# A change to a kernel

A Trainium2 kernel in raw Bass. Each change is traced through the code before it is run; then its result is given, and at the end why.

## The inputs

The reference program's inputs, by name, type and shape:

~~~text
x: float32 [8, 112, 256]
ctx_1024: float32 [8, 375, 256]
g_xattn: float32 [2]
g_ffn: float32 [2]
L0_xattn_Wq: float32 [256, 256]
L0_xattn_Wkv: float32 [256, 512]
L0_xattn_Wp: float32 [256, 256]
L0_xattn_bp: float32 [256]
L0_xattn_ln_g: float32 [16]
L0_xattn_ln_b: float32 [16]
L0_ffn_weight: float32 [256, 256]
L0_ffn_aux_weight1: float32 [256, 256]
L0_ffn_aux_weight2: float32 [256, 256]
L0_ffn_bias: float32 [256]
L1_xattn_Wq1: float32 [256, 512]
L1_xattn_Wk1: float32 [256, 512]
L1_xattn_Wv1: float32 [256, 512]
L1_xattn_Wk2: float32 [256, 512]
L1_xattn_Wv2: float32 [256, 512]
L1_xattn_Wo: float32 [512, 256]
L1_xattn_bo: float32 [256]
L1_ffn_gate_w: float32 [8, 256]
L1_ffn_gate_up_proj: float32 [8, 2048, 256]
L1_ffn_down_proj: float32 [8, 256, 1024]
~~~

## The kernel

This version passes the check below. Parts that the changes do not touch are left out, as marked.

~~~python
import itertools
import numpy as np
import concourse.bass as bass
from concourse import mybir
from contextlib import ExitStack
F = mybir.dt.float32
FR = mybir.dt.float32r
I32 = mybir.dt.int32
U32 = mybir.dt.uint32
ALU = mybir.AluOpType
ACT = mybir.ActivationFunctionType
AX = mybir.AxisListType
NB, NQ, NC, D = 8, 112, 375, 256
H0, H1 = 16, 8
NT = NB * NQ
NE, NI = 8, 1024
KT1 = [(0, 112), (112, 125), (237, 125), (362, 125)]
EPS = 1e-5
LAST, FAR, ZERO_ROWS = 2 * NT, 3 * NT, 4608
ROW = D + 2
class Order:
    def __init__(self):
        self.entries, self.ordinal, self.total = [], {}, {}
    def put(self, stage, *i):
        self.total[stage] = self.total.get(stage, 0) + 1
        self.ordinal[(stage, *i)] = self.total[stage]
        self.entries.append((stage, *i))
    def n(self, stage, *i):
        return self.ordinal[(stage, *i)]
class Engine:
    def __init__(self, eng):
        self.eng, self.met = eng, [{}]
    def wait_ge(self, sem, value):
        if self.met[-1].get(sem.name, 0) < value:
            self.eng.wait_ge(sem, value)
            self.met[-1][sem.name] = value
def matmul3(e, out, a, b, start, stop):
    (ah, al), (bh, bl) = a, b
    e.matmul(out, ah, bh, start=start, stop=False)
    e.matmul(out, ah, bl, start=False, stop=False)
    return e.matmul(out, al, bh, start=False, stop=stop)
def f_(ap):
    return ap.bitcast(F)
NPAIR = NB * H1 // 2
LAST_A = 2 * NB - 1
SPLIT_FROM = 2
PAIRED = [(n, f) for n in range(NB, 2 * NB) for f in range(H1 // 2)]
NQUAD = NB * H0 // 4
BANK_USERS = ("xt", "kp", "v", "spk", "spq", "qt2", "ff0", "ff1", "ff2", "k1", "q1", "v1", "obT", "awT", "wo", "f2",
              "rt0", "rt4", "rb")
def emptied_by(stage, *i):
    other = {"rb": "rbc", "obT": "aw", "awT": "aT", "rt0": "rt1", "rt4": "rt5"}
    if stage in ("wo", "f2"):
        return "res", i[0] % NB, 2 if stage == "f2" else 1 if i[0] < NB else 3
    if stage in ("kp", "v"):
        return {"kp": "kq", "v": "vc"}[stage], i[0], i[1]
    return (other.get(stage, stage + "c"), *i)
QUAD = ((-0.75, "S0"), (1.22, "max0"), (3.39, "qt2"), (3.89, "qt2c"), (7.55, "st"), (8.87, "ex"), (10.69, "V0"))
FIRST = ((-30, "stats0", 0), (-29.76, "rs0", 0), (-29, "wq"), (-24.69, "norm", 0, 0), (-25, "gain"),
         (-20, "kp", 0, 1, 0), (-18.3, "kp", 0, 1, 1), (-17, "kq", 0, 1), (-16.4, "xt", 0, 0), (-16.2, "xtc", 0, 0),
         (-16, "kp", 0, 0, 0), (-15.6, "kss", 0, 1), (-14.5, "kp", 0, 0, 1), (-13.2, "kq", 0, 0), (-12, "kss", 0, 0),
         (-11.23, "v", 0, 0, 0), (-10.63, "v", 0, 0, 1), (-9.73, "vc", 0, 0), (-9.63, "v", 0, 1, 0),
         (-9.23, "vc", 0, 1), (-6.27, "ksc", 0, 1), (-6.72, "spk", 0, 0), (-5.24, "spkc", 0, 0),
         (-5.67, "spk", 0, 1), (-4.15, "spkc", 0, 1), (-3.5, "ksc", 0, 0), (-3.09, "qaff", 0), (-2.7, "spk", 0, 2),
# ... lines 65 to 70 left out
PREP = ((-36, "cs"), (-32.63, "norm", 0), (-32.44, "kp", 1, 0), (-32.74, "xt", 0), (-30.56, "xtc", 0),
# ... lines 72 to 75 left out
VALUES = ((-14.52, "v", 1, 0), (-13.63, "vc", 1), (-0.92, "v", 0, 0), (2.34, "v", 0, 1), (3.43, "vc", 0))
# ... lines 77 to 80 left out
PAIR = ((0.42, "S"), (3.2, "sc"), (9.43, "T"), (12.38, "V"))
PAIR_LAST = ((-1.71, "S"), (4.7, "T"), (9.69, "V"))
# ... lines 83 to 93 left out
TAIL_LAST = ((1.58, "rv"), (4.84, "rb"), (6.92, "rbc"), (8.1, "aT"), (9.72, "wo"), (10.67, "res", 3),
             (12.58, "stats", 3), (13.49, "norm", 3), (14.22, "xt", 3), (14.2, "xtc", 3), (15.77, "rt0"),
             (18.07, "rt1"), (19.41, "rt2"), (19.96, "rt3"), (22.21, "rt4"), (24.61, "rt5"))
SPLIT = ((4.0, 0), (4.74, 1), (6.9, 2), (15.65, 3), (15.74, 4), (21.52, 5))
WARM = {("kp", 0, 1, 0): 36, ("spk", 0, 0): 26, ("spk", 0, 2): 24, ("xt", NB - 1, 3): 18, ("rt4", NB - 1): 26, ("xin", 0): 56}
def attention_order():
    order, timed = Order(), []
    TQ, TP, TL = 5.5, 6.4, 4.4
    T1 = TQ * NQUAD + 4
    def at(time, *entry):
        timed.append((time, len(timed), entry))
    for d, stage, *i in FIRST:
        at(d, stage, *i)
    for b in range(1, NB):
        at(-11 + 0.3 * b, "stats0", b)
    for b in range(NB):
        t = 4 * TQ * b
        for d, stage, *i in (PREP if b >= 2 else ()) + (VALUES if b >= 1 else ()) + TAIL0:
            at(t + d, stage, b, *i)
    for k, stage in enumerate(("ff0", "ff0c", "ff1", "ff1c", "ff2", "ff2c")):
        at((9.5, 11.7, 16.5, 19.7, 21.5, 24.7)[k], stage)
    for q in range(NQUAD):
        for d, stage in QUAD:
            at(TQ * q + d, stage, q)
    pair_at = [T1 + TP * p if p < NPAIR - 4 else T1 + TP * (NPAIR - 4) + TL * (p - NPAIR + 4) for p in range(NPAIR)]
    for b in range(NB):
        for d, stage, *i in PREP1 if b else FIRST1:
            at(pair_at[4 * max(b - 1, 0)] + d, stage, b, *i)
    for p, (n, f) in enumerate(PAIRED):
        last = n == 2 * NB - 1
        for d, stage in PAIR_LAST if last else PAIR:
            at(pair_at[p] + d, stage, n, f)
        if f == H1 // 2 - 1:
            for d, stage, *i in TAIL_LAST if last else TAIL1:
                at(pair_at[p] + d, stage, n if stage in ("rv", "rb", "rbc", "aT", "wo") else n - NB, *i)
    at(T1 + 5, "rconst")
    at(6, "wkv", 0)
    at(27, "wkv", 1)
    at(140, "w2", 0)
    at(150, "w2", 1)
    for d, c in SPLIT:
        at(pair_at[NPAIR - 4] + d, "split", 0, c)
    for _, _, entry in sorted(timed):
        order.put(*entry)
    return order
# ... lines 139 to 185 left out
def build(nc, A, out):
    ctx = ExitStack()
    with ctx:
        def sb(name, shape, dt=F):
            return ctx.enter_context(nc.sbuf_tensor(name, shape, dt))
        sems = {}
        def s(name):
            if name not in sems:
                sems[name] = ctx.enter_context(nc.semaphore("s_" + name))
            return sems[name]
        def overlay(size, *groups):
            made = {}
            for group in groups:
                with ExitStack() as own:
                    for name, n, dt in group:
                        made[name] = own.enter_context(nc.sbuf_tensor(name, [128, n], dt))
            sb(groups[0][0][0] + "_all", [128, size])
            return made
        ps = ctx.enter_context(nc.psum_tensor("ps", [128, 8, 512], F))
        ident = sb("ident", [128, 128])
        X = sb("X", [NQ, NB, D])
        XN = sb("XN", [NQ, NB, ROW])
        st = sb("st", [NQ, NB, 6])
# ... lines 209 to 215 left out
        B = overlay(30720,
# ... lines 217 to 226 left out
        def tile(name, *shape):
            a = B[name][0:shape[0], :]
            if len(shape) == 3:
                a = a.rearrange("p (a b) -> p a b", a=shape[1])
            if len(shape) == 4:
                a = a.rearrange("p (a b c) -> p a b c", a=shape[1], b=shape[2])
            return a
        CT, ZT = tile("CT", 128, 2, 3000), tile("ZT", 128, 4 * ROW)
        KT = [tile(f"KT{i}", 128, 4, 376) for i in range(2)]
        QA, QB = ([tile(f"{n}{i}", 128, 448) for i in range(2)] for n in ("QA", "QB"))
        KN = [tile(f"KN{i}", 125, 4, 512) for i in range(2)]
        kraw = tile("kraw", 125, 2, 512)
        V0 = [tile(f"V0{i}", 125, 3, 512) for i in range(2)]
        KK = [tile(f"KK{i}", 128, 8, 488) for i in range(2)]
        QL = [tile(f"QL{i}", 128, 2, 4, NQ) for i in range(2)]
        VV = [tile(f"VV{i}", 125, 4, 512) for i in range(2)]
        W1 = {n: tile(n, 128, 2, 512) for n in w1n}
        WO = tile("WO", 128, 4, 256)
        WR, WL = [B[f"WR{i}"] for i in range(3)], [B[f"WL{i}"] for i in range(3)]
        WH = [B[f"WH{i}"] for i in range(2)]
        WS, XGf = overlay(3584, [("WS", 3584, F)], [("XGf", 3584, FR)]).values()
        XTf, XTo = overlay(1792, [("XT", 1792, F)], [("XTo", 1536, FR)]).values()
        XT = XTf[:, :].rearrange("p (a b) -> p a b", a=2)
        def cols(o, a, b):
            return WS[:, o:o + a * b].rearrange("p (a b) -> p a b", a=a)
        Wq0, Wkv, Wp = cols(0, 2, 256), cols(512, 2, 512), cols(1536, 2, 256)
        FW = [cols(2048 + 512 * i, 2, 256) for i in range(3)]
        GW = sb("GW", [128, 2, NE])
        bias = sb("bias", [NQ, 3, D])
        PF = sb("P", [128, 5120])
        P = PF[0:NQ, 0:2048].rearrange("p (a b) -> p a b", a=4)
        PT = PF[:, 2048:4736].rearrange("p (a b) -> p a b", a=6)
        PQ = PF[0:125, 1088:5120].rearrange("p (a b) -> p a b", a=3)
# ... lines 260 to 270 left out
        FT, FC = (S2[:, o:o + 512].rearrange("p (a b) -> p a b", a=2) for o in (2048, 2560))
        tt = sb("tt", [NQ, 2, D])
        G, Bt = (S2[0:NQ, i * 256:(i + 1) * 256] for i in range(2))
        CS = [tile(f"CS{i}", 128, 2, 2, 376) for i in range(2)]
# ... lines 275 to 277 left out
        R = {n: sb("r_" + n, [NQ, NB, NE]) for n in ("p", "e1", "o1", "e2", "o2", "p2", "m", "t", "u")}
# ... lines 279 to 289 left out
        EX = sb("EX", [128, NE, 3, 2])
# ... lines 291 to 297 left out
        xs = nc.dram_tensor("xs", [NE * NT, ROW], F).ap()
        ys = nc.dram_tensor("ys", [ZERO_ROWS + NE * 3 * 128, D], F).ap()
        def weight(x, t_):
            return EX[:, x, t_, 0:1]
        def result_rows(x, t_):
            return bass.IndirectOffsetOnAxis(ap=rows_i[:, x, t_:t_ + 1], axis=0)
        def scatter(e, rows, src):
            return e.indirect_dma_start(ys, rows, src, None)
        PTf = PF[:, 1536:5120]
        HS = PTf[:, 0:1024]
        SG, H32 = (PTf[:, o:o + 1024].rearrange("p (a b) -> p a b", a=2) for o in (1024, 2048))
        HT = HTf[:, 0:3072].rearrange("p (j v n) -> p j v n", j=3, v=2)
        HTo = (HTf[:, 3072:4096], XTo[:, 0:1024])
        XGT = XGf[:, 0:2048].rearrange("p (j v n) -> p j v n", j=2, v=2)
        XGTo = XTo[:, 1024:1536].rearrange("p (v n) -> p v n", v=2)
        YSo = PTf[:, 3072:3328]
        YS = cols(2048, 4, 256)
        XG = PF[:, 0:1280].rearrange("p (a b) -> p a b", a=5)
# ... lines 316 to 325 left out
        def bank(*entry):
            return 5 + bank_use[entry][0]
        def bank_sem(*entry):
            return s(f"bank{bank_use[entry][0]}")
        def emptied(*entries):
            values = {}
            for entry in entries:
                k, n = bank_use[entry]
                values[k] = max(values.get(k, 0), n)
            return [(s(f"bank{k}"), v) for k, v in values.items()]
        PAIRS = [(0, 1), (2, 3), (4, 7)]
# ... lines 337 to 340 left out
        def pair_done(*entry):
            u = pair_use[entry]
            return s(f"pair{u % 3}"), u // 3 + 1
        def pair(n, f):
            return (n - NB) * (H1 // 2) + f
        def scores_of(n):
            return pair(n, H1 // 2)
        def first_layer_left(w, b):
            w.wait_ge(s("st"), 4 * (NB - 1 + b))
            w.wait_ge(s("av0"), 4 * (NB - 1 + b))
        def split_done(x, c):
            return s("wl"), 6 * x + c + 1
        ONES_SET, PS_SET, ZT_SET, KV_SET, Q_SET, G_SET = 2, 5, 4, 11, 17, 19
        ID_SET, MH_SET, V0_SET, KN1_SET, PAD_SET = 2, 3, 8, 10, 12
        def heads(tile_):
            return tile_.rearrange("p (h d) -> p h d", d=32)
        def keep_warm(e, w, *entry):
            w.wait_ge(s("pool0"), ID_SET)
            for _ in range(WARM.get(entry, 0)):
                e.transpose(ps[:, 0, 0:128], ident[:, :], ident[:, :])
        def context0(e, to, b, j, cs):
            off = j * 125
            for k in range(2):
                if b < SPLIT_FROM:
                    t = e.matmul(to, CT[:, k, b * NC + off:b * NC + off + 125], Wkv[:, k, cs], start=(k == 0),
                                 stop=(k == 1))
                else:
                    t = matmul3(e, to, [CS[b % 2][:, v, k, off:off + 125] for v in range(2)],
                                [W_[:, k, cs] for W_ in Wkvs], k == 0, k == 1)
            return t
        def tensor_attention(e, w):
            def take(*entry):
                k, n = bank_use[entry]
                if n > 1:
                    w.wait_ge(s(f"bank{k}"), n - 1)
                return 5 + k
            for stage, *i in order.entries:
# ... lines 378 to 387 left out
                elif stage == "kp":
# ... lines 389 to 393 left out
                    else:
                        w.wait_ge(s("ws"), 1)
                        w.wait_ge(s("cs"), context_split("cs", b))
                    if (p, z) == (0, 1):
                        w.wait_ge(s("dve0"), Q_SET)
# ... lines 399 to 407 left out
                elif stage == "v":
                    b, p, z = i
                    bk = bank(stage, b, p, 0) if z else take(stage, b, p, 0)
                    if b >= SPLIT_FROM:
                        w.wait_ge(s("ws"), 2)
                        w.wait_ge(s("cs"), context_split("cs", b))
                    t = context0(e, ps[0:125, bk, z * 256:(z + 1) * 256], b, 2 if p else z, slice(256, 512))
                    if z or p:
# ... lines 416 to 426 left out
                elif stage == "spq":
                    b, = i
                    bk = take(stage, b)
                    w.wait_ge(s("qaff"), 3 * (b + 1))
                    for g in range(4):
                        t = e.transpose(ps[:, bk, g * NQ:(g + 1) * NQ], KN[b % 2][0:NQ, 3, g * 128:(g + 1) * 128],
                                        ident[0:NQ, 0:NQ])
                    t.then_inc(s("spq"), 1)
                elif stage == "S0":
                    q, = i
                    b, k = divmod(q, 4)
                    if q >= 2:
                        w.wait_ge(s("ex"), q - 1)
                    if k == 0:
                        for sem_, v in emptied(*(("spk", b, j) for j in range(3)), ("spq", b)):
                            w.wait_ge(sem_, v)
                    for g in range(4):
                        rows = slice(32 * g, 32 * g + 32)
                        t = e.matmul(ps[0:NQ, g, 0:NC], QA[b % 2][rows, k * NQ:(k + 1) * NQ], KT[b % 2][rows, k, 0:NC],
                                     start=True, stop=True, tile_position=(32 * g, 0))
                    t.then_inc(s("sc0"), 1)
                elif stage == "qt2":
                    q, = i
                    b, k = divmod(q, 4)
                    bk = take(stage, q)
                    w.wait_ge(s("smax"), q + 1)
                    e.transpose(ps[:, bk, 0:NQ], KN[b % 2][0:NQ, 3, k * 128:(k + 1) * 128],
                                ident[0:NQ, 0:NQ]).then_inc(s("qt2"), 1)
                elif stage == "st":
                    q, = i
                    b, k = divmod(q, 4)
                    w.wait_ge(s("dve0"), PS_SET)
                    w.wait_ge(s("smax"), min(q + 2, NQUAD))
                    for sem_, v in emptied(("qt2", q)):
                        w.wait_ge(sem_, v)
                    for j, g in itertools.product(range(3), range(4)):
                        rows = slice(32 * g, 32 * g + 32)
                        t = e.matmul(ps[0:125, g, j * NQ:(j + 1) * NQ], KT[b % 2][rows, k, j * 125:(j + 1) * 125],
                                     QB[b % 2][rows, k * NQ:(k + 1) * NQ], start=True, stop=True,
                                     tile_position=(32 * g, 0))
                    t.then_inc(s("st"), 1)
                elif stage == "V0":
                    q, = i
                    b, k = divmod(q, 4)
                    w.wait_ge(s("ex"), q + 1)
                    if k == 0:
                        if b:
                            w.wait_ge(s("ob"), b)
                        for sem_, v in emptied(("v", b, 0, 0), ("v", b, 1, 0)):
                            w.wait_ge(sem_, v)
                    for j in range(3):
                        for g in range(4):
                            o = (4 * k + g) * 32
                            t = e.matmul(ps[32 * g:32 * g + 32, 4, k * NQ:(k + 1) * NQ], V0[b % 2][:, j, o:o + 32],
                                         PQ[:, q % 3, (3 * g + j) * NQ:(3 * g + j + 1) * NQ],
                                         start=(j == 0), stop=(j == 2), tile_position=(0, 32 * g))
# ... lines 483 to 511 left out
                elif stage == "k1":
# ... lines 513 to 515 left out
                    w.wait_ge(s("ws"), 4)
                    w.wait_ge(s("cs"), context_split("cs1", b))
                    for k in range(2):
                        matmul3(e, ps[:, bk, NQ:488], [W_[:, k, f * 128:(f + 1) * 128] for W_ in W2s[0]],
# ... lines 520 to 537 left out
                elif stage == "v1":
# ... lines 539 to 542 left out
                    else:
                        w.wait_ge(s("ws"), 4)
                        w.wait_ge(s("cs"), context_split("cs1", b))
                    off = (j - 1) * 125
                    for k in range(2):
# ... lines 548 to 553 left out
                    t.then_inc(s("v1"), 1)
                elif stage == "S":
                    n, f = i
                    b, p = n - NB, pair(n, f)
                    buf = b % 2
                    if p == 0:
                        w.wait_ge(s("smax"), NQUAD)
                        w.wait_ge(s("ex"), NQUAD)
                    else:
                        w.wait_ge(s("prob"), 2 * p)
                    for sem_, v in emptied(("k1", b, f), ("q1", b)):
                        w.wait_ge(sem_, v)
                    for k, (qv, kv) in enumerate(((0, 0), (0, 1), (1, 0))):
                        for z in range(2):
                            rows = slice(64 * z, 64 * z + 64)
                            t = e.matmul(ps[0:NQ, z, 0:488], QL[buf][rows, qv, f, :], KK[buf][rows, 2 * f + kv, :],
                                         start=(k == 0), stop=(k == 2), tile_position=(64 * z, 0))
# ... lines 571 to 754 left out
        def counts(e, w):
            return [count_of(e, w, x) for x in range(NE + 1)]
        def count_of(e, w, x):
            w.wait_ge(s("cnt"), 1)
            return e.value_load(cnt[0:1, x:x + 1], min_val=0, max_val=NT)
        def pairs_out(w, x):
            before = [pair_use[q] for q in moe.entries[:moe.entries.index(("over", x))] if q in pair_use]
            for k in range(3):
                w.wait_ge(s(f"pair{k}"), 1 + max(u // 3 for u in before if u % 3 == k))
        def sent_before(w, x, k):
            if k:
                w.wait_ge(s(f"far_y{x}"), 16 * k)
            else:
                w.wait_ge(s("last_y"), 16)
                w.wait_ge(s("far_done"), x)
        def skipped(e, sem, before, by):
            with e.Else():
                if before:
                    e.wait_ge(sem, before)
                e.sem_inc(sem, by)
# ... lines 775 to 799 left out
        def vector_start(e, w):
            e.memset(KN[0], 0.0).then_inc(s("dve0"), 1)
            w.wait_ge(s("dve0"), 1)
            e.memset(KN[0][:, 0:3, :].rearrange("p t (h d) -> p (t h) d", d=32)[:, :, 16:17], 1.0).then_inc(s("dve0"), 1)
            e.memset(ps[:, 5:8, :], 0.0).then_inc(s("dve0"), 1)
            e.memset(ZT, 0.0).then_inc(s("dve0"), 1)
            e.memset(ps[:, 2:4, :], 0.0).then_inc(s("dve0"), 1)
            centre_weights(e, w, Wkv, "in_Wkv", PS_SET)
        def centre_weights(e, w, W, what, at):
            w.wait_ge(s(what), 16)
            for k in range(2):
                h = W[:, k, 0:256].rearrange("p (h d) -> p h d", d=16)
                e.tensor_reduce(S2[:, 960:976], h, AX.X, ALU.add).then_inc(s("dve0"), 1)
                w.wait_ge(s("dve0"), at + 1)
                e.tensor_scalar(S2[:, 976:992], S2[:, 960:976], 1.0 / 16, None, ALU.mult).then_inc(s("dve0"), 1)
                w.wait_ge(s("dve0"), at + 2)
                e.tensor_tensor(h, h, S2[:, 976:992].unsqueeze(2).to_broadcast([128, 16, 16]),
                                ALU.subtract).then_inc(s("dve0"), 1)
                at += 3
            w.wait_ge(s("dve0"), at)
        def vector_attention(e, w):
            for stage, *i in order.entries:
                if stage == "stats0":
                    b, = i
                    w.wait_ge(s("in_x" if b >= 2 else "in_x0"), 16)
                    e.bn_stats(st[:, b, :], X[:, b, :]).then_inc(s("stats0"), 1)
                    w.wait_ge(s("stats0"), 2 * b + 1)
                    e.bn_aggr(mv[:, b, :], st[:, b, :]).then_inc(s("stats0"), 1)
                elif stage == "wq":
                    centre_weights(e, w, Wq0, "in_Wq", KV_SET)
# ... lines 830 to 835 left out
                elif stage in ("cs", "cs1"):
# ... lines 837 to 839 left out
                    e.tensor_tensor(buf[:, 1, :, 0:NC], CT[:, :, i[0] * NC:(i[0] + 1) * NC], f_(buf[:, 0, :, 0:NC]),
                                    ALU.subtract).then_inc(s("cs"), 1)
                elif stage in ("wkv", "w2"):
                    W, high, low, n = weights_split(stage, *i)
                    w.wait_ge(s("wsa"), n)
                    e.tensor_tensor(low, W, f_(high), ALU.subtract).then_inc(s("ws"), 1)
                elif stage == "stats":
                    b, r = i
                    k = 2 * o_("stats", b, r)
                    w.wait_ge(s("radd"), radd_value(b, r))
                    e.bn_stats(st[:, b, :], X[:, b, :]).then_inc(s("stats"), 1)
                    w.wait_ge(s("stats"), k - 1)
                    e.bn_aggr(mv[:, b, :], st[:, b, :]).then_inc(s("stats"), 1)
                elif stage == "norm":
                    b, r = i
# ... lines 855 to 868 left out
                elif stage == "ksc":
# ... lines 870 to 872 left out
                    if b >= 2:
                        for j in (0, 1) if p else (2,):
                            w.wait_ge(s("spk"), o_("spk", b - 2, j))
                        if p == 0:
                            w.wait_ge(s("qt2"), 4 * (b - 1))
                    out_ = KN[b % 2].rearrange("p t (h d) -> p (t h) d", d=32)[:, 32 - 32 * p:64 - 32 * p, 0:16]
                    e.tensor_tensor(out_, kraw[:, p, :].rearrange("p (h d) -> p h d", d=16),
                                    sr[:, p, :].unsqueeze(2).to_broadcast([125, 32, 16]), ALU.mult).then_inc(s("ksc"), 1)
                elif stage == "spkc" and i[1] != 2:
                    keys_copy(e, w, *i)
                elif stage == "max0":
                    q, = i
                    b, k = divmod(q, 4)
                    w.wait_ge(s("sc0"), q + 1)
                    e.tensor_reduce(heads(KN[b % 2][0:NQ, 3, :])[:, 4 * k:4 * k + 4, 16], ps[0:NQ, 0:4, 0:NC], AX.X,
                                    ALU.max, negate=True).then_inc(s("smax"), 1)
                elif stage == "k1c":
                    b, f = i
                    buf, bk = b % 2, bank("k1", b, f)
                    if b < 2 and f == 0:
                        first_layer_left(w, b)
# ... lines 894 to 975 left out
        def context_split(stage, b):
            return b - SPLIT_FROM + 1 if stage == "cs" else NB - SPLIT_FROM + b + 1
        def weights_split(stage, k):
            if stage == "wkv":
                cs = slice(256 * k, 256 * k + 256)
                return Wkv[:, :, cs], Wkvs[0][:, :, cs], Wkvs[1][:, :, cs], k + 1
            return W1["Wv2" if k else "Wk2"], *W2s[k], k + 3
        radd_order = [(x[1], x[2] if x[0] == "res" else 2) for x in order.entries
                      if x[0] == "radd" or x[0] == "res" and x[2] != 2]
        def radd_value(b, r):
            return radd_order.index((b, r)) + 1
        def keys_copy(e, w, b, j):
            w.wait_ge(s("spk"), o_("spk", b, j))
            if b >= 2:
                w.wait_ge(s("sc0"), 4 * (b - 1))
                w.wait_ge(s("st"), 4 * (b - 1))
            dst = KT[b % 2][:, :, j * 125:(j + 1) * 125]
            src = ps[:, bank("spk", b, j), 0:500].rearrange("p (g n) -> p g n", g=4)
            if j == 2:
                t = e.activation(dst, src, ACT.Copy)
            else:
                t = e.tensor_copy(dst, src)
            t.then_inc(bank_sem("spk", b, j), 1)
        def pt_copy(e, w, n, f, z):
# ... lines 1000 to 1004 left out
            else:
                w.wait_ge(s("av0"), NQUAD)
            dst, src = PT[0:125, 2 * (p % 3) + z, 0:wd], ps[0:125, 2 + z, 0:wd]
            if z == 0:
# ... lines 1009 to 1011 left out
        def vector_route(e, w, stage, b):
# ... lines 1013 to 1015 left out
            if stage == "rt1":
                bk = bank("rt0", b)
                w.wait_ge(s("rt0"), b + 1)
                e.tensor_reduce(q["mx"], ps[0:NQ, bk, 0:8], AX.X, ALU.max).then_inc(s("rmax"), 1)
                w.wait_ge(s("rmax"), b + 1)
                e.tensor_scalar(r["t"], ps[0:NQ, bk, 0:8], q["mx"], None, ALU.subtract).then_inc(bank_sem("rt0", b), 1)
            elif stage == "rt2":
                w.wait_ge(s("rexp"), b + 1)
                e.tensor_reduce(q["z"], r["u"], AX.X, ALU.add).then_inc(s("rchain"), 1)
                w.wait_ge(s("rchain"), c + 1)
                e.reciprocal(q["d"], q["z"]).then_inc(s("rchain"), 1)
# ... lines 1027 to 1044 left out
            else:
# ... lines 1046 to 1056 left out
                for oh, s_, i_ in ((r["o1"], q["a"], i1), (r["o2"], q["b"], i2)):
                    w.wait_ge(s("rchain"), at)
                    e.tensor_tensor(r["t"], r["u"], oh, ALU.mult).then_inc(s("rchain"), 1)
                    w.wait_ge(s("rchain"), at + 1)
                    e.tensor_reduce(s_, r["t"], AX.X, ALU.add).then_inc(s("rchain"), 1)
                    w.wait_ge(s("rchain"), at + 2)
                    e.tensor_copy(i_[:, b:b + 1], s_).then_inc(s("rchain"), 1)
                    at += 3
        def first_of(e, w, at, src, v, eq, mx, oh):
            w.wait_ge(s("rchain"), at)
            e.tensor_reduce(v, src, AX.X, ALU.max).then_inc(s("rchain"), 1)
            w.wait_ge(s("rchain"), at + 1)
            e.scalar_tensor_tensor(eq, src, v, dec[:, :], ALU.is_equal, ALU.mult).then_inc(s("rchain"), 1)
            w.wait_ge(s("rchain"), at + 2)
            e.tensor_reduce(mx, eq, AX.X, ALU.max).then_inc(s("rchain"), 1)
            w.wait_ge(s("rchain"), at + 3)
            e.tensor_scalar(oh, eq, mx, None, ALU.is_equal).then_inc(s("rchain"), 1)
        def vector_experts(e, w):
# ... lines 1075 to 1079 left out
            e.tensor_copy(cnt[:, 0:NE], R["t"][:, 0, :]).then_inc(s("cnt0"), 1)
            e.tensor_reduce(r1["d"][:, 0:1], R["t"][:, 0, :], AX.X, ALU.max).then_inc(s("cnt0"), 1)
            w.wait_ge(s("cnt0"), 3)
            e.tensor_copy(cnt[:, NE:NE + 1], r1["d"][:, 0:1]).then_inc(s("cnt"), 1)
# ... lines 1084 to 1148 left out
        def vector_tile(e, w, k):
            pe, act, dve = s("tile_pe"), s("tile_act"), s("tile_dve")
            w.wait_ge(act, 6 * k + 1)
            e.tensor_tensor(XGTo[:, 1, :], ps[:, 5, 0:256], f_(XGTo[:, 0, :]), ALU.subtract).then_inc(dve, 1)
            for q in range(2):
                w.wait_ge(pe, 6 * k + 2 + q)
                w.wait_ge(act, 6 * k + 2 + q)
                e.tensor_tensor(HS[:, q * 512:(q + 1) * 512], SG[:, q, :], ps[:, 2 * q + 1, :], ALU.mult).then_inc(dve, 1)
            for q, bk in ((0, 4), (1, 7)):
                o = slice(q * 512, (q + 1) * 512)
                w.wait_ge(act, 6 * k + 4 + q)
                e.tensor_tensor(HTo[1][:, o], ps[:, bk, :], f_(HTo[0][:, o]), ALU.subtract).then_inc(dve, 1)
        def split_low(e, w, x, c):
            cs = slice(c * 1024, (c + 1) * 1024)
            w.wait_ge(s("wh"), 6 * x + c + 1)
            e.tensor_tensor(WL[x % 3][:, cs], WR[x % 3][:, cs], f_(WH[x % 2][:, cs]),
                            ALU.subtract).then_inc(s("wl"), 1)
        def add_by_choice(e, w, src, sem, done):
            for k in range(4):
                c, bs = k // 2, slice(4 * (k % 2), 4 * (k % 2) + 4)
                w.wait_ge(s(sem.format(k)), 16 if "{" in sem else 64)
                if c:
                    w.wait_ge(s(done), k - 1)
                e.tensor_tensor(X[:, bs, :], X[:, bs, :], src[:, c, bs, :], ALU.add).then_inc(s(done), 1)
        def vector_combine(e, w):
            for k in range(4):
                bs = slice(2 * k, 2 * k + 2)
                w.wait_ge(s("comb"), 3 + k // 2)
                w.wait_ge(s(f"in_l{k}"), 16)
                e.tensor_tensor(X[:, bs, :], X[:, bs, :], Y7[:, bs, :], ALU.add).then_inc(s("last"), 1)
        def scalar_start(e, w):
            e.dma_start(CT[:, :, 0:375], A["ctxT"].rearrange("(k p) n -> p k n", p=128)[:, :, 0:375]).then_inc(s("in_ct0"), 16)
            e.dma_start(Wq0[:, :, :], A["L0_xattn_Wq"].rearrange("(k p) n -> p k n", p=128)).then_inc(s("in_Wq"), 16)
            e.dma_start(G, A["lng16"].partition_broadcast(NQ)).then_inc(s("in_g"), 16)
            e.dma_start(Bt, A["lnb16"].partition_broadcast(NQ)).then_inc(s("in_bt"), 16)
            e.dma_start(gt[:, 0:2], A["g_xattn"].partition_broadcast(128)).then_inc(s("in_gx"), 16)
            e.dma_start(gt[:, 2:4], A["g_ffn"].partition_broadcast(128)).then_inc(s("in_gf"), 16)
            w.wait_ge(s("in_gx"), 16)
            w.wait_ge(s("in_gf"), 16)
            e.activation(tg[:, :], gt[:, :], ACT.Tanh).then_inc(s("act0"), 1)
        def scalar_attention(e, w):
            for stage, *i in order.entries:
# ... lines 1191 to 1199 left out
                elif stage in ("cs", "cs1"):
# ... lines 1201 to 1209 left out
                    elif stage == "cs1":
                        for f in range(4):
                            w.wait_ge(s("k1"), o_("k1", b - 2, f))
                            w.wait_ge(s("v1"), o_("v1", b - 2, f))
                    e.activation(buf[:, 0, :, 0:NC], CT[:, :, b * NC:(b + 1) * NC], ACT.Copy).then_inc(s("csa"), 1)
                elif stage in ("wkv", "w2"):
                    k, = i
# ... lines 1217 to 1244 left out
                elif stage == "spkc" and i[1] == 2:
                    keys_copy(e, w, *i)
                elif stage == "spqc":
                    b, = i
                    w.wait_ge(s("spq"), b + 1)
                    if b >= 2:
                        w.wait_ge(s("sc0"), 4 * (b - 1))
                    e.activation(QA[b % 2], ps[:, bank("spq", b), 0:448], ACT.Copy).then_inc(bank_sem("spq", b), 1)
                elif stage == "qt2c":
                    q, = i
                    b, k = divmod(q, 4)
                    w.wait_ge(s("qt2"), q + 1)
                    if b >= 2:
                        w.wait_ge(s("st"), 4 * (b - 1))
                    e.activation(QB[b % 2][:, k * NQ:(k + 1) * NQ], ps[:, bank("qt2", q), 0:NQ],
                                 ACT.Copy).then_inc(bank_sem("qt2", q), 1)
                elif stage == "ex":
                    q, = i
                    w.wait_ge(s("st"), q + 1)
                    if q >= 3:
                        w.wait_ge(s("av0"), q - 2)
                    e.activation(PQ[:, q % 3, :].rearrange("p (g n) -> p g n", g=4), ps[0:125, 0:4, 0:3 * NQ],
                                 ACT.Exp).then_inc(s("ex"), 1)
                elif stage in ("ff0c", "ff1c", "ff2c"):
                    src = stage[:3]
                    dst = {"ff0": FT, "ff1": FC, "ff2": FW[0]}[src]
                    w.wait_ge(s(src), 1)
                    w.wait_ge(s("dve0"), Q_SET)
                    e.activation(dst, ps[:, bank(src), :].rearrange("p (a b) -> p a b", a=2),
# ... lines 1274 to 1304 left out
                elif stage == "S":
# ... lines 1306 to 1308 left out
                    elif p == 1:
                        w.wait_ge(s("av0"), NQUAD)
                    for z in range(2):
                        k = 2 * (p % 2) + z
# ... lines 1313 to 1345 left out
                elif stage == "rt1":
                    b, = i
                    for sem_, v in emptied(("rt0", b)):
                        w.wait_ge(sem_, v)
                    e.activation(R["u"][:, b, :], R["t"][:, b, :], ACT.Exp).then_inc(s("rexp"), 1)
        def scalar_experts(e, w):
            w.wait_ge(s("rstd"), 2 * order.total["stats"])
# ... lines 1353 to 1356 left out
            for stage, *i in moe.entries:
# ... lines 1358 to 1397 left out
                elif stage == "far":
                    with e.If(count[NE] > 384):
                        w.met.append(dict(w.met[-1]))
                        for x in range(NE):
                            with e.If(count[x] > 384):
# ... lines 1403 to 1405 left out
                                for c in range(6):
                                    cs = slice(c * 1024, (c + 1) * 1024)
                                    e.activation(WH[0][:, cs], WR[0][:, cs], ACT.Copy).then_inc(s("far_wh"), 1)
                                for k in range(4):
                                    sent_before(w, x, k)
# ... lines 1411 to 1419 left out
        def scalar_tile(e, w, k, x):
            pe, act = s("tile_pe"), s("tile_act")
            w.wait_ge(pe, 6 * k + 1)
            e.activation(XGTo[:, 0, :], ps[:, 5, 0:256], ACT.Copy).then_inc(act, 1)
            for q in range(2):
                w.wait_ge(pe, 6 * k + 2 + q)
                e.activation(SG[:, q, :], ps[:, 2 * q, :], ACT.Silu).then_inc(act, 1)
            for q, bk in ((0, 4), (1, 7)):
                w.wait_ge(pe, 6 * k + 4 + q)
                e.activation(HTo[0][:, q * 512:(q + 1) * 512], ps[:, bk, :], ACT.Copy).then_inc(act, 1)
            w.wait_ge(pe, 6 * k + 6)
            e.activation(YSo, ps[:, 6, 0:256], ACT.Copy, scale=weight(x, 2)).then_inc(act, 1)
        def split_high(e, w, x, c):
            cs = slice(c * 1024, (c + 1) * 1024)
            w.wait_ge(s(f"wg{x % 3}{c // 2}"), 16 * (x // 3 + 1))
            if x >= 2:
                w.wait_ge(s("down"), 8 * (x - 1))
            e.activation(WH[x % 2][:, cs], WR[x % 3][:, cs], ACT.Copy).then_inc(s("wh"), 1)
        def pool_start(e, w):
            e.memset(ident[:, :], 0.0).then_inc(s("pool0"), 1)
# ... lines 1440 to 1444 left out
            for k in range(2):
                e.memset(V0[k], 0.0).then_inc(s("pool0"), 1)
                w.wait_ge(s("pool0"), 5 + 2 * k)
                e.memset(V0[k].rearrange("p b (h d) -> p (b h) d", d=32)[:, :, 16:17], 1.0).then_inc(s("pool0"), 1)
            e.memset(KN[1], 0.0).then_inc(s("pool0"), 1)
            w.wait_ge(s("pool0"), 9)
            e.memset(KN[1][:, 0:3, :].rearrange("p t (h d) -> p (t h) d", d=32)[:, :, 16:17], 1.0).then_inc(s("pool0"), 1)
            for k in range(2):
                e.tensor_copy(CS[k][:, :, :, NC:NC + 1], mhalf[:, 0:4].rearrange("p (v k n) -> p v k n", v=2, k=2)).then_inc(
                    s("pool0"), 1)
        def pool_attention(e, w):
            for stage, *i in order.entries:
# ... lines 1457 to 1490 left out
                elif stage == "rconst":
# ... lines 1492 to 1502 left out
                    e.affine_select(out=tri[:, :], in_=ones[:, :], compare_op=ALU.is_ge, fill=0.0, base=-1,
                                    pattern=[[1, NQ]], channel_multiplier=-1).then_inc(s("rconst"), 1)
                    w.wait_ge(s("av0"), NQUAD)
                    w.wait_ge(s("kp"), order.total["kq"])
                    w.wait_ge(s("v"), order.total["vc"])
# ... lines 1508 to 1609 left out
            def pk(name):
                return A[name].rearrange("(k p) n -> p k n", p=128)
# ... lines 1612 to 1623 left out
            for n in w1n:
                e.dma_start(W1[n], pk("L1_xattn_" + n)).then_inc(s("in_" + n), 16)
            e.dma_start(WO, pk("L1_xattn_Wo")).then_inc(s("in_WO"), 16)
            e.dma_start(GW[:, :, :], pk("gate_wT")).then_inc(s("in_GW"), 16)
        def sync_attention(e, w):
            w.wait_ge(s("dve0"), ZT_SET)
            w.wait_ge(s("sc0"), 8)
            dz = xs.rearrange("(p r) d -> p (r d)", p=128)
            for k in range(14):
                e.dma_start(dz[:, k * 4 * ROW:(k + 1) * 4 * ROW], ZT).then_inc(s("zero"), 16)
            for k in range(ZERO_ROWS // 512):
                e.dma_start(ys[512 * k:512 * (k + 1), :].rearrange("(p r) d -> p (r d)", p=128),
                            ZT[:, 0:4 * D]).then_inc(s("zero"), 16)
# ... lines 1637 to 1705 left out
        def results(at):
            return ys[at:at + NT, :].rearrange("(q b) d -> q b d", b=NB)
        def by_choice(e, dst, at, sem):
            for k in range(4):
                c, bs = k // 2, slice(4 * (k % 2), 4 * (k % 2) + 4)
                e.dma_start(dst[:, c, bs, :], results(at + c * NT)[:, bs, :]).then_inc(s(sem.format(k)), 16)
        def sync_combine(e, w):
            for k in range(4):
                w.wait_ge(s(f"y{k}"), 16 * (NE // 2))
            w.wait_ge(s("last_y"), 16)
            for k in range(4):
                bs = slice(2 * k, 2 * k + 2)
                e.dma_start(Y7[:, bs, :], results(1 + LAST)[:, bs, :]).then_inc(s(f"in_l{k}"), 16)
            for k in range(4):
                bs = slice(2 * k, 2 * k + 2)
                w.wait_ge(s("last"), k + 1)
                e.dma_start(out[bs].rearrange("b q d -> q b d"), X[:, bs, :]).then_inc(s("out"), 16)
            w.wait_ge(s("out"), 16 * 4)
        block = ctx.enter_context(nc.Block())
        @block.sync
        def _(e):
            w = Engine(e)
            sync_start(e, w)
            sync_attention(e, w)
            sync_experts(e, w)
            sync_combine(e, w)
        @block.gpsimd
        def _(e):
            w = Engine(e)
            pool_start(e, w)
            pool_attention(e, w)
            pool_experts(e, w)
        @block.scalar
        def _(e):
            w = Engine(e)
            scalar_start(e, w)
            scalar_attention(e, w)
            scalar_experts(e, w)
        @block.vector
        def _(e):
            w = Engine(e)
            vector_start(e, w)
            vector_attention(e, w)
            vector_experts(e, w)
            vector_combine(e, w)
        @block.tensor
        def _(e):
            w = Engine(e)
            tensor_attention(e, w)
            tensor_experts(e, w)
def kernel(**inputs):
# ... lines 1757 to 1762 left out
    host["lng16"] = np.tile(a["L0_xattn_ln_g"], 16)
    host["lnb16"] = np.tile(a["L0_xattn_ln_b"], 16)
# ... lines 1765 to 1769 left out
    for name, v in host.items():
        v = np.ascontiguousarray(v)
        arrays[f"in_{name}"] = v
        args[name] = nc.dram_tensor(f"in_{name}", v.shape, mybir.dt.from_np(v.dtype), kind="ExternalInput").ap()
    out = nc.dram_tensor("out_0", (NB, NQ, D), F, kind="ExternalOutput").ap()
# ... lines 1775 to 1778 left out
~~~

## The check

Each version is built for the chip and then run in the instruction-level simulator with its race detector on. The run must end, and the outputs must be finite and agree with the reference within bounds. A version can fail by a data race, a semaphore race, a deadlock, NaN or inf, wrong values, a read of memory that it has not written, or a refusal by the build. The simulator fills memory that was never written with NaN and refuses most reads of bytes that still belong to an earlier tile.

## Change 1, to the kernel above

~~~diff
--- before.py
+++ after.py
@@ -55,7 +55,8 @@
     if stage in ("kp", "v"):
         return {"kp": "kq", "v": "vc"}[stage], i[0], i[1]
     return (other.get(stage, stage + "c"), *i)
-QUAD = ((-0.75, "S0"), (1.22, "max0"), (3.39, "qt2"), (3.89, "qt2c"), (7.55, "st"), (8.87, "ex"), (10.69, "V0"))
+QUAD = ((-0.75, "S0", 0), (0.52, "max0", 0), (1.95, "S0", 1), (3.2, "max0", 1), (4.5, "qt2"), (5.0, "qt2c"),
+        (7.5, "st", 0), (8.6, "ex", 0), (10.3, "st", 1), (11.3, "ex", 1), (12.6, "V0"))
 FIRST = ((-30, "stats0", 0), (-29.76, "rs0", 0), (-29, "wq"), (-24.69, "norm", 0, 0), (-25, "gain"),
          (-20, "kp", 0, 1, 0), (-18.3, "kp", 0, 1, 1), (-17, "kq", 0, 1), (-16.4, "xt", 0, 0), (-16.2, "xtc", 0, 0),
          (-16, "kp", 0, 0, 0), (-15.6, "kss", 0, 1), (-14.5, "kp", 0, 0, 1), (-13.2, "kq", 0, 0), (-12, "kss", 0, 0),
@@ -113,8 +114,8 @@
     for k, stage in enumerate(("ff0", "ff0c", "ff1", "ff1c", "ff2", "ff2c")):
         at((9.5, 11.7, 16.5, 19.7, 21.5, 24.7)[k], stage)
     for q in range(NQUAD):
-        for d, stage in QUAD:
-            at(TQ * q + d, stage, q)
+        for d, stage, *i in QUAD:
+            at(TQ * q + d, stage, q, *i)
     pair_at = [T1 + TP * p if p < NPAIR - 4 else T1 + TP * (NPAIR - 4) + TL * (p - NPAIR + 4) for p in range(NPAIR)]
     for b in range(NB):
         for d, stage, *i in PREP1 if b else FIRST1:
@@ -346,7 +347,7 @@
         def scores_of(n):
             return pair(n, H1 // 2)
         def first_layer_left(w, b):
-            w.wait_ge(s("st"), 4 * (NB - 1 + b))
+            w.wait_ge(s("st"), 8 * (NB - 1 + b))
             w.wait_ge(s("av0"), 4 * (NB - 1 + b))
         def split_done(x, c):
             return s("wl"), 6 * x + c + 1
@@ -433,14 +434,14 @@
                                         ident[0:NQ, 0:NQ])
                     t.then_inc(s("spq"), 1)
                 elif stage == "S0":
-                    q, = i
+                    q, z = i
                     b, k = divmod(q, 4)
                     if q >= 2:
-                        w.wait_ge(s("ex"), q - 1)
+                        w.wait_ge(s("ex"), 2 * (q - 2) + z + 1)
                     if k == 0:
                         for sem_, v in emptied(*(("spk", b, j) for j in range(3)), ("spq", b)):
                             w.wait_ge(sem_, v)
-                    for g in range(4):
+                    for g in (2 * z, 2 * z + 1):
                         rows = slice(32 * g, 32 * g + 32)
                         t = e.matmul(ps[0:NQ, g, 0:NC], QA[b % 2][rows, k * NQ:(k + 1) * NQ], KT[b % 2][rows, k, 0:NC],
                                      start=True, stop=True, tile_position=(32 * g, 0))
@@ -449,17 +450,17 @@
                     q, = i
                     b, k = divmod(q, 4)
                     bk = take(stage, q)
-                    w.wait_ge(s("smax"), q + 1)
+                    w.wait_ge(s("smax"), 2 * q + 2)
                     e.transpose(ps[:, bk, 0:NQ], KN[b % 2][0:NQ, 3, k * 128:(k + 1) * 128],
                                 ident[0:NQ, 0:NQ]).then_inc(s("qt2"), 1)
                 elif stage == "st":
-                    q, = i
+                    q, z = i
                     b, k = divmod(q, 4)
                     w.wait_ge(s("dve0"), PS_SET)
-                    w.wait_ge(s("smax"), min(q + 2, NQUAD))
+                    w.wait_ge(s("smax"), min(2 * (q + 1) + z + 1, 2 * NQUAD))
                     for sem_, v in emptied(("qt2", q)):
                         w.wait_ge(sem_, v)
-                    for j, g in itertools.product(range(3), range(4)):
+                    for j, g in itertools.product(range(3), (2 * z, 2 * z + 1)):
                         rows = slice(32 * g, 32 * g + 32)
                         t = e.matmul(ps[0:125, g, j * NQ:(j + 1) * NQ], KT[b % 2][rows, k, j * 125:(j + 1) * 125],
                                      QB[b % 2][rows, k * NQ:(k + 1) * NQ], start=True, stop=True,
@@ -468,7 +469,7 @@
                 elif stage == "V0":
                     q, = i
                     b, k = divmod(q, 4)
-                    w.wait_ge(s("ex"), q + 1)
+                    w.wait_ge(s("ex"), 2 * q + 2)
                     if k == 0:
                         if b:
                             w.wait_ge(s("ob"), b)
@@ -557,8 +558,8 @@
                     b, p = n - NB, pair(n, f)
                     buf = b % 2
                     if p == 0:
-                        w.wait_ge(s("smax"), NQUAD)
-                        w.wait_ge(s("ex"), NQUAD)
+                        w.wait_ge(s("smax"), 2 * NQUAD)
+                        w.wait_ge(s("ex"), 2 * NQUAD)
                     else:
                         w.wait_ge(s("prob"), 2 * p)
                     for sem_, v in emptied(("k1", b, f), ("q1", b)):
@@ -881,10 +882,11 @@
                 elif stage == "spkc" and i[1] != 2:
                     keys_copy(e, w, *i)
                 elif stage == "max0":
-                    q, = i
+                    q, z = i
                     b, k = divmod(q, 4)
-                    w.wait_ge(s("sc0"), q + 1)
-                    e.tensor_reduce(heads(KN[b % 2][0:NQ, 3, :])[:, 4 * k:4 * k + 4, 16], ps[0:NQ, 0:4, 0:NC], AX.X,
+                    h = 4 * k + 2 * z
+                    w.wait_ge(s("sc0"), 2 * q + z + 1)
+                    e.tensor_reduce(heads(KN[b % 2][0:NQ, 3, :])[:, h:h + 2, 16], ps[0:NQ, 2 * z:2 * z + 2, 0:NC], AX.X,
                                     ALU.max, negate=True).then_inc(s("smax"), 1)
                 elif stage == "k1c":
                     b, f = i
@@ -987,8 +989,8 @@
         def keys_copy(e, w, b, j):
             w.wait_ge(s("spk"), o_("spk", b, j))
             if b >= 2:
-                w.wait_ge(s("sc0"), 4 * (b - 1))
-                w.wait_ge(s("st"), 4 * (b - 1))
+                w.wait_ge(s("sc0"), 8 * (b - 1))
+                w.wait_ge(s("st"), 8 * (b - 1))
             dst = KT[b % 2][:, :, j * 125:(j + 1) * 125]
             src = ps[:, bank("spk", b, j), 0:500].rearrange("p (g n) -> p g n", g=4)
             if j == 2:
@@ -1248,23 +1250,24 @@
                     b, = i
                     w.wait_ge(s("spq"), b + 1)
                     if b >= 2:
-                        w.wait_ge(s("sc0"), 4 * (b - 1))
+                        w.wait_ge(s("sc0"), 8 * (b - 1))
                     e.activation(QA[b % 2], ps[:, bank("spq", b), 0:448], ACT.Copy).then_inc(bank_sem("spq", b), 1)
                 elif stage == "qt2c":
                     q, = i
                     b, k = divmod(q, 4)
                     w.wait_ge(s("qt2"), q + 1)
                     if b >= 2:
-                        w.wait_ge(s("st"), 4 * (b - 1))
+                        w.wait_ge(s("st"), 8 * (b - 1))
                     e.activation(QB[b % 2][:, k * NQ:(k + 1) * NQ], ps[:, bank("qt2", q), 0:NQ],
                                  ACT.Copy).then_inc(bank_sem("qt2", q), 1)
                 elif stage == "ex":
-                    q, = i
-                    w.wait_ge(s("st"), q + 1)
+                    q, z = i
+                    w.wait_ge(s("st"), 2 * q + z + 1)
                     if q >= 3:
                         w.wait_ge(s("av0"), q - 2)
-                    e.activation(PQ[:, q % 3, :].rearrange("p (g n) -> p g n", g=4), ps[0:125, 0:4, 0:3 * NQ],
-                                 ACT.Exp).then_inc(s("ex"), 1)
+                    cs = slice(6 * z * NQ, 6 * (z + 1) * NQ)
+                    e.activation(PQ[:, q % 3, cs].rearrange("p (g n) -> p g n", g=2),
+                                 ps[0:125, 2 * z:2 * z + 2, 0:3 * NQ], ACT.Exp).then_inc(s("ex"), 1)
                 elif stage in ("ff0c", "ff1c", "ff2c"):
                     src = stage[:3]
                     dst = {"ff0": FT, "ff1": FC, "ff2": FW[0]}[src]
@@ -1627,7 +1630,7 @@
             e.dma_start(GW[:, :, :], pk("gate_wT")).then_inc(s("in_GW"), 16)
         def sync_attention(e, w):
             w.wait_ge(s("dve0"), ZT_SET)
-            w.wait_ge(s("sc0"), 8)
+            w.wait_ge(s("sc0"), 16)
             dz = xs.rearrange("(p r) d -> p (r d)", p=128)
             for k in range(14):
                 e.dma_start(dz[:, k * 4 * ROW:(k + 1) * 4 * ROW], ZT).then_inc(s("zero"), 16)
~~~

### Trace

1. Hunks in order.
   - QUAD: S0, max0, st and ex each become two entries z=0,1; times of max0, qt2, qt2c, st, ex and V0 move (V0 10.69 to 12.6).
   - `attention_order`: the QUAD loop passes `*i` on. T1, TQ and PAIR are untouched.
   - `first_layer_left`: st count 4 to 8 per batch.
   - Tensor S0: banks g=2z,2z+1; wait on ex 2(q-2)+z+1.
   - qt2: smax 2q+2. st: smax 2(q+1)+z+1, capped at 64; banks 2z,2z+1. V0: ex 2q+2.
   - Tensor S, p==0: smax and ex at 2*NQUAD.
   - max0: heads h to h+1, banks 2z,2z+1. `keys_copy`, spqc, qt2c: sc0 and st times 8.
   - ex: PQ columns 672z to 672z+671, two banks. `sync_attention`: sc0 16.

2. Constants: H0=16, NB=8, so NQUAD = 8*16//4 = 32, and sc0, smax, st and ex each end at 64. Times sort entry by entry, and the tensor, vector, scalar and gpsimd engines each walk `order.entries` in that sorted order. For quad q, z=0 then z=1: S0 -0.75, 1.95, next quad 4.75; max0 0.52, 3.2, 6.02; st 7.5, 10.3, 13.0; ex 8.6, 11.3, 14.1. Every semaphore therefore rises in the order (q,0),(q,1),(q+1,0), and value 2q+z+1 names (q,z). All the counts in the new waits match this.

3. Does S0(1,0) overwrite banks 0,1 before max0(0,0) has read them? For q=1 there is no ex wait. Tensor order places qt2(0) at 4.5 before S0(1,0) at 4.75, and qt2(0) executes `w.wait_ge(s("smax"), 2 * q + 2)` = 2, so both first maxima have completed. The margin is 0.25 of a time unit, but the sort makes it definite. This closes.

4. Middle trip on banks 0,1, q=5. st(5,0) waits smax 13, which is max0(6,0), so the scores of quad 6 have been read. ex(5,0) waits st 11. S0(7,0) waits ex 11, which is ex(5,0). Banks 2,3 run the same way: st(5,1) waits smax 14, ex(5,1) waits st 12, S0(7,1) waits ex 12. The two halves use different banks, so a reader of one half and a TensorE write of the other half do not meet; the Trainium skill's PSUM page makes bank and quadrant the unit of collision.

5. Can the new interleaving block the tensor queue in mid-run? S0(7,0) is at 38.5-0.75 = 37.75, just before st(5,1) at 27.5+10.3 = 37.8. It needs ex(5,0), fed by st(5,0) at 35.0, already issued. st(5,1) needs max0(6,1), fed by S0(6,1) at 34.95. S0(7,1) at 40.45 needs ex(5,1), fed by st(5,1) at 37.8. No entry waits on a later one here.

6. Indices and operands. PQ's layout is (3g+j)*NQ; for z=1, g=2 begins at column 6*112 = 672 and the slice ends at 1344, the same region that V0 reads. The destination has g=2, n=336; the source is two banks by 336. max0 writes two heads from a [112,2,375] read, and qt2 of the quad waits for both. V0 waits 2q+2, so both halves of PQ are present. PQ slot reuse waits av0 q-2, which V0(q-3) supplies at 5.5q-3.9, early enough.

7. Batch guards. `keys_copy` at b=2 waits sc0 8 and st 8: quads 0 to 3 of batch 0, both halves. spqc and qt2c agree. `first_layer_left` at b=0 waits st 56 (28 quads), the same point as before. `sync_attention` waits sc0 16 for eight quads, as the earlier 8 did. These are plain doublings.

8. The end of the quad phase meets the pair phase. T1 = TQ * NQUAD + 4 = 5.5*32+4 = 180, and pair_at[0] = 180. `PAIRED[0]` is (8, 0), which is not the last n, so PAIR applies: S(8,0) is at 180 + 0.42 = 180.42. The last quad q=31 starts at 5.5*31 = 170.5: st(31,0) at 178.0, ex(31,0) at 179.1, st(31,1) at 180.8, ex(31,1) at 181.8, V0(31) at 183.1.

9. Is S(8,0) then ahead of an instruction it needs? On the tensor queue, 180.42 sorts before 180.8, so the loop emits S(8,0) before st(31,1). S(8,0) has p = 0 and waits `w.wait_ge(s("smax"), 2 * NQUAD)` and `w.wait_ge(s("ex"), 2 * NQUAD)`, 64 each. smax 64 is max0(31,1) at 173.7, fed by S0(31,1) at 172.45; that is met. ex 64 is reached only by ex(31,1), which waits `w.wait_ge(s("st"), 2 * q + z + 1)` = 64. The 64th st increment belongs to st(31,1), behind S(8,0) on the same tensor queue.

10. Could another increment supply it? The printed ex increments are one for each (q,z), 64 in total, so with ex(31,1) missing the value stays at 63. The printed st increments likewise stay at 63. The `Engine.wait_ge` filter omits a wait only when an equal or higher value was already awaited on that queue; before S(8,0) the largest tensor wait on ex is 2*30+2 = 62 from V0(30) at 177.6, so the wait is emitted. A wait belongs to the in-order tensor stream, and the LDWEIGHTS pull-ahead that the Trainium skill describes for TensorE does not move MATMULs past one another.

11. Check against the old times: st(31) was at 170.5+7.55 = 178.05, before 180.42, so ex 32 could be reached before S; V0(31) at 181.19 lay after S without harm. Moving the second st half to 10.3 while T1 leaves only 4 units makes the cycle new.

12. Remaining place: V0 is later by 1.91, and TAIL0's entries that follow it are in left-out lines, so their order against V0(4b+3) at 22b+29.1 cannot be checked. It is not needed for the finding.

13. Weighing: the half-by-half bank hand-over, counts and shapes hold on the printed lines. The cycle S(8,0) -> ex(31,1) -> st(31,1) -> S(8,0) is fixed by sorted times and holds on every schedule. The forecast is a deadlock at the entry to the pair phase, with no earlier race seen.

Verdict before the run: it deadlocks (chance of passing: 3 in 100).

### Result

The version deadlocked.

~~~text
DeadlockException: Deadlock detected!
simulate(): machine quiescent with 22 timeline(s) still parked — deadlock:
  core 0 I-100: parked on SemWait { wait: SyncWait { sync_type: semaphore, id: 120, ant_name: Some("s_v1"), wait_mode: sem_ge_imm, wait_value: Some(32), wait_reg: None }, receive_overhead_ns: 0 }
  core 0 I-2202: parked on SemWait { wait: SyncWait { sync_type: semaphore, id: 219, ant_name: Some("s_nm"), wait_mode: sem_ge_imm, wait_value: Some(1), wait_reg: None }, receive_overhead_ns: 8 }
  core 0 I-4267: parked on SemWait { wait: SyncWait { sync_type: semaphore, id: 124, ant_name: Some("s_scores"), wait_mode: sem_ge_imm, wait_value: Some(1), wait_reg: None }, receive_overhead_ns: 7 }
  core 0 I-733: parked on SemWait { wait: SyncWait { sync_type: semaphore, id: 180, ant_name: Some("s_rinv"), wait_mode: sem_ge_imm, wait_value: Some(1), wait_reg: None }, receive_overhead_ns: 35 }
[cut]
~~~

## Trying a fix

Step 9 found this cycle. The cut message fits it: `s_scores` and `s_nm` await 1, so the pair phase is stalled at its start. With the wait for `ex` 64 kept, a repair must put S(8,0) after st(31,1) at 180.8 and, likely for ScalarE, after ex(31,1) at 181.8; moving `T1` does both.

~~~diff
--- before.py
+++ after.py
@@ -101,5 +101,5 @@
     order, timed = Order(), []
     TQ, TP, TL = 5.5, 6.4, 4.4
-    T1 = TQ * NQUAD + 4
+    T1 = TQ * NQUAD + 6
     def at(time, *entry):
         timed.append((time, len(timed), entry))
~~~

`T1` becomes 182 and S(8,0) 182.42, so both st(31,1) at 180.8 and ex(31,1) at 181.8 precede it on every queue. V0(31) at 183.1 stays behind S(8,0), as before the change. No written count, buffer or quad entry moves. The risk is the order of batch 7's tail against the shifted preparation of the pair phase, whose left-out entries share the rotating banks; that is moderate to small. Chance of passing: 77 in 100.

The patched version passed the check.

The run confirms that `T1` alone, two units later, ends the deadlock; the patched version was not run on a chip. It cures the fault and keeps both halves. It gives up the earlier places in the order of the pair phase, its preparation and `rconst`. The try's "so the pair phase is stalled at its start" guesses at left-out lines, since no printed line waits on `s_scores` or `s_nm`. Its ScalarE need was not tested alone.

## Why change 1 failed

An engine takes its instructions in the sorted order of `order.entries`, so a wait must sort after every entry on its own queue that the awaited count depends on, directly or through other queues; a phase's full count is the case here. This rule comes from the code: the sort and the in-order waits.

Before the change the value 4 in `T1` gave that order: st(31) at 178.05 and ex(31) at 179.37 both came before 180.42.

A chip would hang too (not run): the Trainium skill's page on debugging hangs names an unsatisfiable set of semaphore waits as a cause.

The trace in hindsight. The forecast was right. Steps 8 to 10 decided it, and they hold. Step 12 rested on left-out lines and said so. For the cycle, the trace followed only the tensor queue's order: the scalar queue's own S entry, also at 180.42, stands before ex(31,1) at 181.8, and its first waits are left out, so a second path to the same stop there is possible but not shown. The result does not settle step 12 for the failing version; the patched version keeps V0 at 12.6, and it passed the check.

To carry over. When a stage is split and its second half moves later in a time-sorted schedule, compare the last iteration's new times with the first entry of the next phase on the same queue, above all where that entry waits for the phase's full count.
